# A change to a kernel

A Trainium2 kernel in Tile. Each change is traced through the code before it is run; then its result is given, and at the end why.

## The inputs

From the reference program:

~~~python
kernel_name = 'mk_adj_seq_d4_adj_256_b119c5'
~~~

The reference program's inputs, by name, type and shape:

~~~text
x: float32 [3327, 256]
adj: int32 [3327, 3327]
L0_gnn_Wt: float32 [64, 256]
L0_gnn_bt: float32 [64]
L0_gnn_Wa: float32 [1, 64]
L0_gnn_ba: float32 [1]
L0_gnn_Wp: float32 [256, 64]
L0_gnn_bp: float32 [256]
L0_gnn_gamma: float32 [256]
L0_gnn_beta: float32 [256]
L1_gnn_w_qkv: float32 [256, 768]
L1_gnn_w_proj: float32 [256, 256]
L1_gnn_b_proj: float32 [256]
L1_gnn_w1: float32 [256, 1024]
L1_gnn_b1: float32 [1024]
L1_gnn_w2: float32 [1024, 256]
L1_gnn_b2: float32 [256]
L1_gnn_g1: float32 [256]
L1_gnn_be1: float32 [256]
L1_gnn_g2: float32 [256]
L1_gnn_be2: float32 [256]
L2_gnn_w_qkv: float32 [256, 768]
L2_gnn_w_proj: float32 [256, 256]
L2_gnn_b_proj: float32 [256]
L2_gnn_w1: float32 [256, 1024]
L2_gnn_b1: float32 [1024]
L2_gnn_w2: float32 [1024, 256]
L2_gnn_b2: float32 [256]
L2_gnn_g1: float32 [256]
L2_gnn_be1: float32 [256]
L2_gnn_g2: float32 [256]
L2_gnn_be2: float32 [256]
L3_gnn_w_qkv: float32 [256, 768]
L3_gnn_w_proj: float32 [256, 256]
L3_gnn_b_proj: float32 [256]
L3_gnn_w1: float32 [256, 1024]
L3_gnn_b1: float32 [1024]
L3_gnn_w2: float32 [1024, 256]
L3_gnn_b2: float32 [256]
L3_gnn_g1: float32 [256]
L3_gnn_be1: float32 [256]
L3_gnn_g2: float32 [256]
L3_gnn_be2: float32 [256]
~~~

## The kernel

This version passes the check below. Parts that the changes do not touch are left out, as marked.

~~~python
from contextlib import ExitStack
import concourse.bass as bass
import concourse.tile as tile
from concourse import mybir
from concourse.masks import make_identity
from concourse._compat import with_exitstack
FP = mybir.dt.float32
BF = mybir.dt.bfloat16
I32 = mybir.dt.int32
AF = mybir.ActivationFunctionType
ALU = mybir.AluOpType
AX = mybir.AxisListType
PSUM = bass.MemoryType.PSUM
DRAM = bass.MemoryType.DRAM
P = 128
N = 3327
D = 256
HEADS = 8
HD = D // HEADS
FF = 1024
# ... lines 21 to 26 left out
NB = (N + P - 1) // P
# ... lines 28 to 31 left out
TB = 4
U32 = mybir.dt.uint32
CAPS = [40, 24, 22, 21, 20, 20, 19, 19, 18, 18, 17, 17, 17,
        16, 16, 15, 15, 15, 14, 14, 13, 13, 12, 12, 11, 10]
LMAX = CAPS[0]
# ... lines 37 to 42 left out
NBUF = 10
CB = 4
FAR = 2.0 ** 100
@with_exitstack
def general_path(ctx: ExitStack, tc: tile.TileContext, ins, out: bass.AP):
    nc = tc.nc
    const = ctx.enter_context(tc.tile_pool(name="const", bufs=1))
    dram = ctx.enter_context(tc.tile_pool(name="dram", bufs=1, space=DRAM))
    ps_big = ctx.enter_context(tc.tile_pool(name="ps_big", bufs=2, space=PSUM))
    ps_tr = ctx.enter_context(tc.tile_pool(name="ps_tr", bufs=2, space=PSUM))
    ps_acc = ctx.enter_context(tc.tile_pool(name="ps_acc", bufs=2, space=PSUM))
    small = ctx.enter_context(tc.tile_pool(name="small", bufs=4))
# ... lines 55 to 77 left out
    with tc.tile_pool(name="l0", bufs=1) as l0, tc.tile_pool(name="l0w", bufs=2) as l0w:
# ... lines 79 to 82 left out
        row = l0.tile([1, 3 * D + 2 * H0 + 1], FP, name="row")
        at = {}
# ... lines 85 to 94 left out
        pt = ps_tr.tile([P, TB, P], FP, tag="tr", name="pt_w")
# ... lines 96 to 100 left out
        def over_partitions(name, n):
            t = l0.tile([P, n], FP, name=f"b_{name}")
            ps = ps_acc.tile([P, D], FP, tag="acc", name=f"pb_{name}")
# ... lines 104 to 112 left out
        for blocks in GROUPS:
            g = blocks[0]
            gr = sum(ROWS[i] for i in blocks)
            pb = ps_big.tile([P, 2, 512], FP, tag="big", name=f"px_{g}")
# ... lines 117 to 123 left out
            for j, i in enumerate(blocks):
                r = ROWS[i]
                ps = ps_acc.tile([P, D], FP, tag="acc", name=f"ph_{i}")
# ... lines 127 to 138 left out
        big = [P, NB, H0]
# ... lines 140 to 147 left out
        for i in range(NB):
# ... lines 149 to 157 left out
            for k0 in range(0, NB, 8):
                ks = list(range(k0, min(k0 + 8, NB)))
                pt = ps_tr.tile([P, 8, P], BF, tag="tr", name=f"ptb_{i}_{k0}")
# ... lines 161 to 204 left out
        for i in range(NB):
            r = ROWS[i]
            pt = ps_tr.tile([P, TB, P], FP, tag="tr", name=f"ptn_{i}")
# ... lines 208 to 210 left out
            ps = ps_acc.tile([P, D], FP, tag="acc", name=f"pp_{i}")
# ... lines 212 to 218 left out
    keep = ctx.enter_context(tc.tile_pool(name="keep", bufs=1))
# ... lines 220 to 223 left out
    work = ctx.enter_context(tc.tile_pool(name="work", bufs=2))
# ... lines 225 to 227 left out
    def load_weights(L):
        w = {}
        def get(name):
            return ins[f"L{L}_gnn_{name}"]
# ... lines 232 to 241 left out
        pt = ps_tr.tile([P, TB, P], FP, tag="tr", name=f"ptc_{L}")
# ... lines 243 to 252 left out
    def qkv(L, w, blocks):
# ... lines 254 to 257 left out
        pb = ps_big.tile([P, 2, 512], FP, tag="big", name=f"pn_{L}_{g}")
# ... lines 259 to 267 left out
        for which, dst in ((0, qT), (1, kT)):
            pq = ps_big.tile([P, 2, 512], FP, tag="big", name=f"pq_{L}_{g}_{which}")
# ... lines 270 to 285 left out
    class Block:
        def __init__(self, L, w, i):
# ... lines 288 to 293 left out
            self.den = small.tile([P, HEADS], FP, tag="den", name=f"den_{self.id}")
        def scores(self, h):
            r, i = self.r, self.i
            p0, c = (h % 4) * HD, h // 4
            S = self.S[h] = scp.tile([P, N], FP, tag="S", name=f"S_{self.id}_{h}")
            part = small.tile([P, len(SCH)], FP, tag="part", name=f"part_{self.id}_{h}")
            for n, (c0, cw) in enumerate(SCH):
                pb = ps_big.tile([P, 2, 512], FP, tag="big", name=f"ps_{self.id}_{h}_{n}")
                pb = pb.rearrange("p a b -> p (a b)")
# ... lines 303 to 315 left out
        def values(self, h):
# ... lines 317 to 319 left out
            S = self.S.pop(h)
            def products(ks, sT):
                for j, k in enumerate(ks):
                    nc.tensor.matmul(self.acc[:r, h * HD:(h + 1) * HD], sT[:ROWS[k], j, :r],
                                     v_sb[:ROWS[k], k, h * HD:(h + 1) * HD],
                                     start=(k == 0), stop=(k == NB - 1))
            before = None
            for n, ks in enumerate(GROUPS):
                pt = ps_tr.tile([P, TB, P], FP, tag="tr", name=f"pt_{self.id}_{h}_{n}")
                for j, k in enumerate(ks):
                    nc.tensor.transpose(pt[:ROWS[k], j, :r], S[:r, k * P:k * P + ROWS[k]],
# ... lines 331 to 333 left out
                for j0, j1, kr in ((0, full, P), (full, len(ks), ROWS[-1])):
                    if j1 > j0:
                        copy = nc.scalar.copy if n % 2 == 0 else nc.vector.tensor_copy
                        copy(sT[:kr, j0:j1, :r], pt[:kr, j0:j1, :r])
# ... lines 338 to 343 left out
        def rest(self):
            return [self.project, self.norm, self.up, self.down]
        def project(self):
            r, w = self.r, self.w
            some = small.tile([P, HEADS], FP, tag="some", name=f"some_{self.id}")
            rec = small.tile([P, HEADS], FP, tag="rec", name=f"rec_{self.id}")
            nc.vector.tensor_scalar(some[:r], self.nmax[:r], -NONE_LEFT, None, ALU.is_lt)
            nc.vector.tensor_mul(rec[:r], self.den[:r], some[:r])
            nc.vector.reciprocal(rec[:r], rec[:r])
            nc.vector.tensor_mul(rec[:r], rec[:r], some[:r])
            o = work.tile([P, HEADS, HD], FP, tag="o", name=f"o_{self.id}")
            nc.vector.tensor_mul(o[:r], self.acc[:r].rearrange("p (h d) -> p h d", d=HD),
                                 rec[:r, :, None].to_broadcast([r, HEADS, HD]))
            o = o.rearrange("p h d -> p (h d)")
            pt = ps_tr.tile([P, TB, P], FP, tag="tr", name=f"pto_{self.id}")
            for c in range(2):
                nc.tensor.transpose(pt[:, c, :r], o[:r, c * P:(c + 1) * P], ident[:r, :r])
            oT = work.tile([P, 2, P], FP, tag="oT", name=f"oT_{self.id}")
            nc.vector.tensor_copy(oT[:, :, :r], pt[:, 0:2, :r])
            ps = ps_acc.tile([P, D], FP, tag="acc", name=f"ppr_{self.id}")
            for c in range(2):
                nc.tensor.matmul(ps[:r], oT[:, c, :r], w["w_proj"][:, c, :],
                                 start=(c == 0), stop=False)
            nc.tensor.matmul(ps[:r], ones[0:1, :r], w["b_proj"], start=False, stop=True)
            xi = x_sb[:r, self.i, :]
            nc.vector.tensor_add(xi, xi, ps[:r])
        def norm(self):
# ... lines 371 to 373 left out
            xn = work.tile([P, D], FP, tag="xn", name=f"xf_{self.id}")
            nc.vector.tensor_scalar(xn, xi, mv[:, 0, 0:1], rs[:, 0:1], ALU.subtract, ALU.mult)
            pt = ps_tr.tile([P, TB, P], FP, tag="tr", name=f"ptf_{self.id}")
            for c in range(2):
                nc.tensor.transpose(pt[:, c, :r], xn[:r, c * P:(c + 1) * P], ident[:r, :r])
            self.fT = work.tile([P, 2, P], FP, tag="fT", name=f"fT_{self.id}")
            norm_T(self.fT, pt, self.w["g2"], self.w["be2"], r)
        def up(self):
            r, w = self.r, self.w
            pb = ps_big.tile([P, 2, 512], FP, tag="big", name=f"pu_{self.id}")
            pb = pb.rearrange("p a (b c) -> p (a b) c", c=P)
            for f in range(FF // P):
                for c in range(2):
                    nc.tensor.matmul(pb[:, f, :r], w["w1"][:, c, f * P:(f + 1) * P],
                                     self.fT[:, c, :r], start=(c == 0), stop=(c == 1))
            self.gT = work.tile([P, FF // P, P], FP, tag="gT", name=f"gT_{self.id}")
            for f in range(FF // P):
                nc.scalar.activation(self.gT[:, f, :r], pb[:, f, :r], AF.Gelu_apprx_tanh,
                                     bias=w["b1"][:, f:f + 1])
        def down(self):
            r, w, i = self.r, self.w, self.i
            ps = ps_acc.tile([P, D], FP, tag="acc", name=f"pd_{self.id}")
            for f in range(FF // P):
                nc.tensor.matmul(ps[:r], self.gT[:, f, :r], w["w2"][:, f, :],
                                 start=(f == 0), stop=False)
            nc.tensor.matmul(ps[:r], ones[0:1, :r], w["b2"], start=False, stop=True)
            xi = x_sb[:r, i, :]
            nc.vector.tensor_add(xi, xi, ps[:r])
            if self.L == LAYERS[-1]:
                nc.sync.dma_start(out[i * P:i * P + r, :], xi)
    for L in LAYERS:
        w = load_weights(L)
        for blocks in GROUPS:
            qkv(L, w, blocks)
        late = []
        before = None
        for i in range(NB):
            b = Block(L, w, i)
            for h in range(HEADS):
                scores = b.scores(h)
                if before is not None:
                    pb, ph = before
                    next(scores)
                    next(scores)
                    for _ in pb.values(ph):
                        next(scores, None)
                    if late:
                        late.pop(0)()
                    if ph == HEADS - 1:
                        late = pb.rest()
# ... lines 424 to 427 left out
        for _ in b.values(h):
# ... lines 429 to 432 left out
def kernel_body(ctx: ExitStack, tc: tile.TileContext, ins, out: bass.AP):
    nc = tc.nc
    keep = ctx.enter_context(tc.tile_pool(name="s_keep", bufs=1))
    dram = ctx.enter_context(tc.tile_pool(name="s_dram", bufs=1, space=DRAM))
# ... lines 437 to 444 left out
def sparse_path(ctx, tc, ins, out, dram, flag):
    nc = tc.nc
    const = ctx.enter_context(tc.tile_pool(name="s_const", bufs=1))
    small = ctx.enter_context(tc.tile_pool(name="s_small", bufs=4))
    ident = const.tile([P, P], FP, name="s_ident")
    make_identity(nc, ident)
    ident_bf = const.tile([P, P], BF, name="s_ident_bf")
# ... lines 452 to 454 left out
    ones_bf = const.tile([P, P], BF, name="s_ones_bf")
    nc.vector.memset(ones_bf, 1.0)
# ... lines 457 to 479 left out
    class Norm:
# ... lines 481 to 493 left out
        def turn(self, j, v, work, pb):
            xn = work.tile([P, D], FP, tag="xn", name=f"xn_{self.name}_{j}")
            nc.scalar.activation(xn, v, AF.Identity, bias=self.nm[:, j:j + 1],
                                 scale=self.rs[:, j:j + 1])
            for c in range(2):
                nc.tensor.transpose(pb[c][:, j * P:(j + 1) * P], xn[:, c * P:(c + 1) * P], ident)
        def out(self, dst, pb, gain, shift):
            n = self.n * P
            for c in range(2):
                nc.scalar.activation(dst[:, c, :n], pb[c][:, :n], AF.Identity,
                                     bias=shift[:, c:c + 1], scale=gain[:, c:c + 1])
    def get(L, name):
        return ins[f"L{L}_gnn_{name}"]
    def gains(L, names, pool, ps, tag):
        cols = pool.tile([16, P], FP, tag="cols", name=f"cols{tag}_{L}")
        o, at = 0, {}
        for name in names:
            n = get(L, name).shape[0] // P
            nc.sync.dma_start(cols[o:o + n, :], get(L, name).rearrange("(c p) -> c p", p=P))
            at[name] = (o, n)
            o += n
        pt = ps(f"ptc{tag}_{L}")
        nc.tensor.transpose(pt[:, :o], cols[:o, :], ident[:o, :o])
        pv = pool.tile([P, 16], FP, tag="pv" + tag, name=f"pv{tag}_{L}")
        nc.scalar.copy(pv[:, :o], pt[:, :o])
        return {k: pv[:, a:a + n] for k, (a, n) in at.items()}
    def load_qkv(L, pool, ps):
        w = pool.tile([P, 2, 3 * D], FP, tag="w_qkv", name=f"s_w_qkv_{L}")
        nc.sync.dma_start(w, get(L, "w_qkv").rearrange("(c p) n -> p c n", p=P))
        return {"w_qkv": w, **gains(L, ("g1", "be1"), pool, ps, "a")}
    with tc.tile_pool(name="a", bufs=1) as a, tc.tile_pool(name="aw", bufs=2) as aw, \
            tc.tile_pool(name="a_tp", bufs=2, space=PSUM) as a_tp, \
            tc.tile_pool(name="a_ps", bufs=3, space=PSUM) as a_ps, \
            tc.tile_pool(name="a_acc", bufs=1, space=PSUM) as a_acc:
        def bank(name):
            return a_ps.tile([P, 512], FP, tag="bank", name=name)
        seg_i = a.tile([P, SEG], I32, name="seg_i")
        nc.gpsimd.iota(seg_i, pattern=[[1, SEG]], base=1, channel_multiplier=0)
        seg1 = a.tile([P, SEG], BF, name="seg1")
# ... lines 533 to 541 left out
        tri = a.tile([P, P], BF, name="tri")
# ... lines 543 to 562 left out
        row = a.tile([1, nrow], FP, name="s_row")
        o = 0
        for name, n in (("gamma", D), ("beta", D), ("bp", D), ("bt", H0), ("Wa", H0), ("ba", 1)):
            src = ins[f"L0_gnn_{name}"]
            nc.sync.dma_start(row[:, o:o + n], src if len(src.shape) == 2 else src[None, :])
# ... lines 568 to 572 left out
        nd = LMAX + 1
        deg = a.tile([P, NB], FP, name="deg")
        nc.vector.memset(deg, 0.0)
        lists = a.tile([P, NB, LMAX], FP, name="lists")
        OH = a.tile([P, NB, nd], BF, name="OH")
        rest_tri = a.tile([P, P], BF, name="rest_tri")
        nc.vector.tensor_sub(rest_tri, ones_bf, tri)
        places = a_acc.tile([P, 512], FP, tag="places", name="places")
        class Block:
            def __init__(self, i):
                self.i, self.r = i, ROWS[i]
            def load(self):
# ... lines 585 to 588 left out
                self.abf = aw.tile([P, PADDED], BF, tag="abf", bufs=3, name=f"s_abf_{i}")
# ... lines 590 to 593 left out
            def turn(self, aT):
                i = self.i
                for k0 in range(0, NB, 7):
                    ks = list(range(k0, min(k0 + 7, NB)))
                    pt = a_tp.tile([P, 8, P], BF, tag="tp", name=f"s_ptb_{i}_{k0}")
                    for m, k in enumerate(ks):
                        nc.tensor.transpose(pt[:, m, :], self.abf[:, k * P:(k + 1) * P], ident_bf)
                    nc.scalar.copy(aT[:, k0:k0 + len(ks), :], pt[:, :len(ks), :])
            def candidates(self):
                i = self.i
                v = aw.tile([P, NSEG, SEG], BF, tag="v", name=f"s_v_{i}")
                nc.vector.tensor_mul(v, self.abf.rearrange("p (s c) -> p s c", c=SEG),
                                     seg1[:, None, :].to_broadcast([P, NSEG, SEG]))
# ... lines 607 to 609 left out
            def list(self):
# ... lines 611 to 615 left out
                for k in range(0, LMAX, 8):
                    top = lists[:, i, k:k + 8]
                    nc.vector.max(out=top, in_=c2)
                    if k + 8 < LMAX:
                        nc.vector.match_replace(out=c2, in_to_replace=top, in_values=c2,
                                                imm_value=0.0)
        def setup():
            wtT = a.tile([P, 2, H0], FP, name="s_wtT")
            S.wpT = a.tile([H0, D], FP, name="s_wpT")
            pt, pt2 = bank("s_pt_w"), bank("s_pt_w2")
            for c in range(2):
                nc.tensor.transpose(pt[:, c * H0:(c + 1) * H0], wt_raw[:, c * P:(c + 1) * P],
                                    ident[:H0, :H0])
                nc.tensor.transpose(pt2[:H0, c * P:(c + 1) * P], wp_raw[:, c, :], ident)
            nc.vector.tensor_copy(wtT, pt[:, :2 * H0].rearrange("p (c h) -> p c h", c=2))
            nc.vector.tensor_copy(S.wpT, pt2[:H0, :D])
            brow = a.tile([P, nrow], FP, name="s_brow")
            for c0 in range(0, nrow, 512):
                cw = min(512, nrow - c0)
                pb = bank(f"s_pb_row_{c0}")
                nc.tensor.matmul(pb[:, :cw], ones[0:1, :], row[:, c0:c0 + cw],
                                 start=True, stop=True)
                nc.scalar.copy(brow[:, c0:c0 + cw], pb[:, :cw])
# ... lines 639 to 645 left out
            def x_turn(g):
                blocks = GROUPS[g]
                xT = aw.tile([P, 2, 512], FP, tag="hT", name=f"s_xT_{g}")
                for c in range(2):
                    pb = bank(f"s_px_{g}_{c}")
                    for j, i in enumerate(blocks):
                        nc.tensor.transpose(pb[:, j * P:(j + 1) * P],
                                            x_sb[:, i, c * P:(c + 1) * P], ident)
                    (nc.vector.tensor_copy if c else nc.scalar.copy)(
                        xT[:, c, :len(blocks) * P], pb[:, :len(blocks) * P])
                turned[g] = xT
            def h_of(g):
                blocks, xT = GROUPS[g], turned.pop(g)
                ph = bank(f"s_ph_{g}").rearrange("p (b h) -> p b h", h=H0)
                for j, i in enumerate(blocks):
# ... lines 661 to 663 left out
                full = [j for j, i in enumerate(blocks) if ROWS[i] == P]
                for j0, j1, r in ((0, len(full), P), (len(full), len(blocks), ROWS[-1])):
                    if j1 > j0:
                        i0 = blocks[j0]
                        nc.vector.tensor_add(
                            h_sb[:r, i0:i0 + j1 - j0, :], ph[:r, j0:j1, :],
                            bt_b[:r, None, :].to_broadcast([r, j1 - j0, H0]))
# ... lines 671 to 675 left out
            hs = S.hs = a.tile([P, NB, 3 * H0 + 1], BF, name="s_hs")
# ... lines 677 to 686 left out
            ph = bank("s_phsum")
# ... lines 688 to 692 left out
            nc.scalar.copy(S.hsum, ph[:, :H0])
            nc.vector.tensor_mul(rest, h_sb, wa_b[:, None, :].to_broadcast([P, NB, H0]))
# ... lines 695 to 698 left out
        class Group:
            def __init__(self, g):
# ... lines 701 to 703 left out
                self.pc = a_acc.tile([P, 512], FP, tag="den", name=f"s_pc_{g}")
# ... lines 705 to 712 left out
            def steps(self):
                return [self.copy, self.back, self.soft, self.mix, self.project, self.add,
                        self.norm, self.norm1, self.turn1, lambda: self.qkv(0),
                        lambda: self.qkv(2), self.store]
            def copy(self):
                g, w = self.g, self.n * P
                self.sa = aw.tile([P, 512], FP, tag="sa", bufs=1, name=f"s_sa_{g}")
                self.sc = aw.tile([H0 + 1, 512], FP, tag="sc", bufs=1, name=f"s_sc_{g}")
                nc.scalar.copy(self.sa[:, :w], self.pa[:, :w])
                nc.scalar.copy(self.sc[:, :w], self.pc[:H0 + 1, :w])
            def back(self):
                g, n, b0 = self.g, self.n, self.blocks[0]
                pb = bank(f"s_pback_{g}").rearrange("p (b d) -> p b d", d=P)
                for j in range(n):
                    nc.tensor.matmul(pb[:, j, :H0 + 1], self.sc[:, j * P:(j + 1) * P],
                                     ident[:H0 + 1, :H0 + 1], start=True, stop=False)
                    nc.tensor.matmul(pb[:, j, :H0], self.sa[:, j * P:(j + 1) * P], S.fold,
                                     start=False, stop=True)
                self.acc = aw.tile([P, 4, H0 + 1], FP, tag="acc", bufs=1, name=f"s_acc_{g}")
                nc.scalar.copy(self.acc[:, :n, :], pb[:, :n, :H0 + 1])
            def soft(self):
                g, n, b0 = self.g, self.n, self.blocks[0]
# ... lines 735 to 737 left out
                sg = S.s[:, b0:b0 + n]
                dg = deg[:, b0:b0 + n]
                nc.vector.tensor_copy(dg, self.acc[:, :n, H0])
                top = sv("top")
                nc.vector.tensor_scalar(top, dg, float(LMAX), None, ALU.min)
                nc.vector.tensor_tensor(OH[:, b0:b0 + n, :],
                                        num[:, None, :nd].to_broadcast([P, n, nd]),
                                        top[:, :, None].to_broadcast([P, n, nd]), ALU.is_equal)
                for j in range(n):
                    i = b0 + j
# ... lines 748 to 771 left out
            def mix(self):
                g, n, b0, acc = self.g, self.n, self.blocks[0], self.acc
                m1, m0, tt = self.m1, self.m0, self.tt
                z = aw.tile([P, 4], FP, tag="s_z", bufs=1, name=f"s_z_{g}")[:, :n]
                nc.vector.tensor_mul(z, deg[:, b0:b0 + n], m1)
# ... lines 777 to 784 left out
                nc.vector.tensor_sub(t3, S.hsum[:, None, :].to_broadcast(shape), acc[:, :n, :H0])
                nc.vector.tensor_mul(t3, t3, m0[:, :, None].to_broadcast(shape))
                nc.vector.tensor_mul(nb, acc[:, :n, :H0], m1[:, :, None].to_broadcast(shape))
                nc.vector.tensor_add(nb, nb, t3)
            def project(self):
                g, n = self.g, self.n
                pt = bank(f"s_ptn_{g}")
                for j in range(n):
                    nc.tensor.transpose(pt[:H0, j * P:(j + 1) * P], self.nb[:, j, :], ident)
                nT = aw.tile([H0, 512], FP, tag="nT", bufs=1, name=f"s_nT_{g}")
                nc.scalar.copy(nT[:, :n * P], pt[:H0, :n * P])
                self.ps = []
                for j0 in range(0, n, 2):
                    ps = bank(f"s_pp_{g}_{j0}").rearrange("p (b d) -> p b d", d=D)
                    for j in range(2):
                        nc.tensor.matmul(ps[:, j, :], ones[0:1, :], row[:, 2 * D:3 * D],
                                         start=True, stop=False)
                        nc.tensor.matmul(ps[:, j, :], nT[:, (j0 + j) * P:(j0 + j + 1) * P], S.wpT,
                                         start=False, stop=True)
                    self.ps.append(ps)
            def add(self):
                b0 = self.blocks[0]
                self.n0 = Norm(self.n, f"l0_{self.g}")
                for k, ps in enumerate(self.ps):
                    xg = x_sb[:, b0 + 2 * k:b0 + 2 * k + 2, :]
                    nc.vector.tensor_add(xg, xg, ps)
                for j, i in enumerate(self.blocks):
                    self.n0.stats(j, x_sb[:, i, :])
                self.n0.scale()
            def norm(self):
                self.n1 = Norm(self.n, f"q1_{self.g}")
                for j, i in enumerate(self.blocks):
# ... lines 817 to 821 left out
            def norm1(self):
                for j, i in enumerate(self.blocks):
                    self.n1.stats(j, x_sb[:, i, :])
                self.n1.scale()
            def turn1(self):
                g = self.g
                self.hT = aw.tile([P, 2, 512], FP, tag="hT", name=f"s_hT_{g}")
                pb = [bank(f"s_pn_{g}_{c}") for c in range(2)]
                for j, i in enumerate(self.blocks):
                    self.n1.turn(j, x_sb[:, i, :], aw, pb)
                self.n1.out(self.hT, pb, S.w1["g1"], S.w1["be1"])
            def qkv(self, j0):
                if j0 == 0:
                    self.ql = aw.tile([P, 4, D + LMAX], FP, tag="ql", name=f"ql_{self.g}")
                for j in range(j0, min(j0 + 2, self.n)):
                    i = self.blocks[j]
                    pk, pq = bank(f"s_pk_{i}"), bank(f"s_pq_{i}")
                    for ps, c0, c1 in ((pk, D, 3 * D), (pq, 0, D)):
                        for c in range(2):
                            nc.tensor.matmul(ps[:, :c1 - c0], self.hT[:, c, j * P:(j + 1) * P],
                                             S.w1["w_qkv"][:, c, c0:c1],
                                             start=(c == 0), stop=(c == 1))
                    kvr = aw.tile([P, 2 * D], FP, tag="kvr", name=f"s_kvr_{i}")
                    nc.scalar.copy(kvr, pk)
                    nc.scalar.mul(self.ql[:, j, :D], pq[:, :D], -HD ** -0.5)
                    nc.scalar.dma_start(kv[1][1 + i * P:1 + (i + 1) * P, :2 * D], kvr)
            def store(self):
                n, b0 = self.n, self.blocks[0]
                nc.vector.tensor_copy(self.ql[:, :n, D:].bitcast(I32), lists[:, b0:b0 + n, :])
                rows = t1[b0 * P:(b0 + n) * P, :].rearrange("(b p) c -> p b c", p=P)
                nc.scalar.dma_start(rows[:, :, :D], x_sb[:, b0:b0 + n, :])
# ... lines 853 to 859 left out
        def some(n):
            for _ in range(n):
                if late:
                    late.pop(0)()
        def turn(i):
            if i % 2 == 0:
                pairs[i // 2] = aw.tile([P, NB, 2 * P], BF, tag="aT", name=f"s_aT_{i}")
            c0 = i % 2 * P
            blk[i].turn(pairs[i // 2][:, :, c0:c0 + P])
        def sums(i):
            groups[i // 4].sums(i % 4 // 2, pairs.pop(i // 2))
            if i % 4 == 3 or i == NB - 1:
                late.extend(groups[i // 4].steps())
        blk[0].load()
        for i in range(NB):
# ... lines 875 to 877 left out
            if i == 0:
                S.w1 = load_qkv(1, a, bank)
# ... lines 880 to 890 left out
        before = a.tile([P, nd], FP, name="before")
# ... lines 892 to 903 left out
        nc.vector.tensor_mul(t, OH, more[:, None, :].to_broadcast([P, NB, nd]))
# ... lines 905 to 909 left out
        nc.vector.tensor_copy(wide, rank[:, :, None].to_broadcast(list(wide.shape)))
        nc.scalar.dma_start(kv[1][1:, 2 * D:].rearrange("(b p) c -> p b c", p=P), wide)
        some(1)
        hib = aw.tile([P, NB, NB], BF, tag="abf", bufs=3, name="hib")
        lim = a.tile([P, NB], FP, name="lim")
        nc.vector.tensor_scalar(lim, num[:, :NB], 1.0, float(P), ALU.add, ALU.mult)
        rank_b = rank[:, :, None].to_broadcast([P, NB, NB])
        nc.vector.tensor_tensor(hib, rank_b, lim[:, None, :].to_broadcast([P, NB, NB]), ALU.is_ge)
        hi = a.tile([P, NB], FP, name="hi")
        nc.vector.tensor_reduce(hi, hib, AX.X, ALU.add)
        lo = a.tile([P, NB], BF, name="lo")
        nc.vector.scalar_tensor_tensor(lo, hi, -float(P), rank, ALU.mult, ALU.add)
        num_bf = a.tile([P, P], BF, name="num_bf")
        nc.vector.tensor_copy(num_bf, num)
        some(1)
        oh_lo = aw.tile([P, NB, P], BF, tag="v", name="oh_lo")
        nc.vector.tensor_tensor(oh_lo, num_bf[:, None, :].to_broadcast([P, NB, P]),
                                lo[:, :, None].to_broadcast([P, NB, P]), ALU.is_equal)
        ids = aw.tile([P, NB, 2, NB], BF, tag="abf", bufs=3, name="ids")
        nc.vector.tensor_tensor(hib, num[:, None, :NB].to_broadcast([P, NB, NB]),
                                hi[:, :, None].to_broadcast([P, NB, NB]), ALU.is_equal)
        nc.vector.tensor_mul(ids[:, :, 0, :], hib, num[:, :NB, None].to_broadcast([P, NB, NB]))
        nc.vector.tensor_scalar(ids[:, :, 1, :], hib, part, None, ALU.mult)
        pp = bank("pp_perm")
# ... lines 934 to 943 left out
        full = aw.tile([P, NB, LMAX], FP, tag="v", name="full")
        nc.vector.tensor_scalar(full, lists, 0.0, None, ALU.is_gt)
        cnt = a.tile([P, NB], FP, name="cnt")
        nc.vector.tensor_reduce(cnt, full, AX.X, ALU.add)
        bad = a.tile([P, NB], FP, name="bad")
        nc.vector.tensor_tensor(bad, deg, cnt, ALU.not_equal)
        worst = const.tile([P, 1 + nd], FP, name="worst")
        nc.vector.memset(worst, 0.0)
        nc.vector.tensor_reduce(worst[:, 0:1], bad, AX.X, ALU.add)
        first = [min([b for b in range(NB) if CAPS[b] <= d], default=NB) for d in range(nd)]
        top = a.tile([1, nd], FP, name="top")
        d = 0
        while d < nd:
            e = d
            while e < nd and first[e] == first[d]:
                e += 1
            nc.vector.memset(top[:, d:e], float(P * first[d]))
            d = e
        nc.vector.tensor_tensor(worst[0:1, 1:], more[0:1, :], top, ALU.is_gt)
        nc.vector.tensor_scalar(worst[0:1, 1:2], before[0:1, 0:1], 1.0, None, ALU.is_gt)
    big = ctx.enter_context(tc.tile_pool(name="b1", bufs=1))
    wts = ctx.enter_context(tc.tile_pool(name="b_wts", bufs=1))
    ring = ctx.enter_context(tc.tile_pool(name="b_ring", bufs=NBUF))
    work = ctx.enter_context(tc.tile_pool(name="b_work", bufs=2))
# ... lines 968 to 997 stand in the diff
    def gather_rows(b):
        nc.gpsimd.indirect_dma_start(
# ... lines 1000 to 1016 stand in the diff
        def issue(self):
            if self.issued == len(self.groups):
                return
            L, W = self.L, KVW[self.L]
            b, s0 = self.groups[self.issued]
            self.issued += 1
            while L == 1 and self.rows < min(NB, ORDER.index(b) + 3):
                gather_rows(ORDER[self.rows])
                self.rows += 1
            n = min(GS, CAPS[b] - s0)
            t = ring.tile([P, GS * KVW[1]], FP, tag="kv", name=f"kv_{L}_{b}_{s0}")
            t = t[:, :GS * W].rearrange("p (s c) -> p s c", c=W)
            for s in range(n):
                k = 2 * D + s0 + s
                nc.gpsimd.indirect_dma_start(
# ... lines 1032 to 1049 stand in the diff
                nc.scalar.copy(t2[:, b, 2 * D + s0:2 * D + s0 + n].bitcast(I32), t[:, :n, 2 * D])
        def softmax(self, b):
            L, S = self.L, CAPS[b]
            sc = self.sc[b][:, :S, :]
            mx = small.tile([P, 1], FP, tag="mx", name=f"mx_{L}_{b}")
            nc.vector.tensor_tensor_reduce(
                sc, sc, pad[b][:, :, None].to_broadcast([P, S, HEADS]), 1.0, FAR,
                ALU.add, ALU.min, mx)
            nc.scalar.activation(sc, sc, AF.Exp, bias=mx, scale=-1.0)
        def weights(self, b):
            L, S = self.L, CAPS[b]
            sc = self.sc[b][:, :S, :]
# ... lines 1062 to 1068 stand in the diff
            n = min(GS, S - s0)
            t = self.tiles.pop((b, s0))
            if s0 == 0:
                while len(self.po) > 1:
                    self.short.pop(0)()
                self.po[b] = ps_o.tile([P, 512], FP, tag="o", name=f"po_{L}_{b}")
            v = t[:, :n, D:2 * D].rearrange("p s (h d) -> p s h d", d=HD)
# ... lines 1076 to 1082 stand in the diff
                                 start=(s0 + s == 0), stop=(s0 + s + 2 >= S),
                                 skip_group_check=True)
            self.issue()
            if s0 + GS >= S:
                self.short += self.block(b)
        def block(self, b):
            L, w, c = self.L, self.w, {}
            x = t2[:, b, :D]
            chunk = CHUNK[b]
            if b == chunk[0]:
                self.n2 = Norm(len(chunk), f"f{L}_{b}")
# ... lines 1094 to 1102 stand in the diff
                        nc.tensor.matmul(pt[:, k * P:(k + 1) * P], c["o"][:, k0:k0 + P], ident,
# ... lines 1104 to 1124 stand in the diff
            n = len(blocks) * P
            b0 = blocks[0]
            x = [t2[:, b, :D] for b in blocks]
            js = range(len(blocks))
            c = {}
            def both(*fs):
                return lambda: [f() for f in fs]
# ... lines 1132 to 1138 stand in the diff
                return one.tile([P, 2, CB * P], FP, tag="hT", name=f"{tag}T_{L}_{b0}")
            def to_hT(key, tag, gain, shift):
                c["hT"] = cols(tag)
                c[key].out(c["hT"], c[tag], gain, shift)
            def up(f):
                c["pu", f] = bank(f"pu_{L}_{b0}_{f}")
                for e in range(2):
                    nc.tensor.matmul(c["pu", f][:, :n], w["w1"][:, e, f * P:(f + 1) * P],
                                     c["hT"][:, e, :n], start=(e == 0), stop=(e == 1))
            def gelu(f):
                g = c["gT", f] = work.tile([P, CB * P], FP, tag="gT", bufs=4,
                                           name=f"gT_{L}_{b0}_{f}")
                nc.scalar.activation(g[:, :n], c.pop(("pu", f))[:, :n], AF.Gelu_apprx_tanh,
# ... lines 1152 to 1170 stand in the diff
                        nc.tensor.transpose(pb[:, k:k + P], c["yT"][:, e, j * P:(j + 1) * P], ident)
            def add(j):
                k = j % 2 * D
                nc.vector.tensor_add(x[j], x[j], c["pd", j // 2 * 2][:, k:k + D])
                if nxt is not None:
                    if j == 0:
                        c["n1"] = Norm(len(blocks), f"n{L}_{b0}")
# ... lines 1178 to 1184 stand in the diff
                                         nxt["w_qkv"][:, e, c0:c1], start=(e == 0), stop=(e == 1))
            def keep(j):
                b = blocks[j]
                kvr = work.tile([P, 2 * D], FP, tag="kvr", name=f"kvr_{L}_{b}")
                nc.scalar.copy(kvr, c["pk", j])
                nc.scalar.mul(t2[:, b, D:2 * D], c["pq", j][:, :D], -HD ** -0.5)
                nc.scalar.dma_start(kv[L + 1][b * P:(b + 1) * P, :], kvr)
            def store(j):
                b = blocks[j]
                r = ROWS[b]
                nc.gpsimd.indirect_dma_start(
                    out=out, in_=t2[:r, b, :D], in_offset=None,
                    out_offset=bass.IndirectOffsetOnAxis(ap=perm[:r, b:b + 1].bitcast(U32), axis=0))
            def at(cost, *fs):
                return (cost, lambda: [f() for f in fs])
            c["n2"] = n2
            k = n / 512
# ... lines 1202 to 1217 stand in the diff
            if nxt is not None:
                steps += [at(2, lambda: c["n1"].scale()), *(at(2, t) for t in turns("n1", "n")),
                          at(2, lambda: to_hT("n1", "n", nxt["g1"], nxt["be1"])),
                          at(3, lambda: qkv(0))]
                for j in js:
                    fs = [lambda j=j: keep(j)]
                    if j + 1 < len(blocks):
                        fs.append(lambda j=j: qkv(j + 1))
                    steps.append(at(3, *fs))
            else:
# ... lines 1228 to 1242 stand in the diff
            def value():
                if todo[0][1] == 0:
# ... lines 1245 to 1261 stand in the diff
                value()
                self.some()
            self.rate = 4.0
            while self.short or self.long:
                self.some()
    w = load_rest(1)
    for L in LAYERS:
        nxt = load_qkv(L + 1, wts, bank) if L < LAYERS[-1] else None
        Layer(L, w, nxt).run()
        if nxt is not None:
            w = load_rest(L + 1)
    total = const.tile([P, 1], FP, name="total")
    nc.vector.tensor_scalar(least, least, 1e30, None, ALU.is_gt)
    nc.vector.tensor_reduce(total, least, AX.X, ALU.add)
    nc.vector.tensor_add(worst[:, 0:1], worst[:, 0:1], total)
    pw = bank("pw_flag")
    nw = worst.shape[1]
    nc.tensor.matmul(pw[:, :nw], ones, worst, start=True, stop=True)
    nc.vector.tensor_reduce(total[0:1, :], pw[0:1, :nw], AX.X, ALU.add)
    nc.vector.tensor_scalar(total[0:1, :], total[0:1, :], 0.0, None, ALU.is_gt)
    nc.vector.tensor_copy(flag, total[0:1, :])
_L0 = ["Wt", "bt", "Wa", "ba", "Wp", "bp", "gamma", "beta"]
_LN = ["w_qkv", "w_proj", "b_proj", "w1", "b1", "w2", "b2", "g1", "be1", "g2", "be2"]
_INS = ["x", "adj"] + [f"L0_gnn_{n}" for n in _L0] + [f"L{i}_gnn_{n}" for i in (1, 2, 3) for n in _LN]
# ... lines 1286 to 1302 left out
~~~

## The check

Each version is built for the chip and then run in the instruction-level simulator with its race detector on. The run must end, and the outputs must be finite and agree with the reference within bounds. A version can fail by a data race, a semaphore race, a deadlock, NaN or inf, wrong values, a read of memory that it has not written, or a refusal by the build. The simulator fills memory that was never written with NaN and refuses most reads of bytes that still belong to an earlier tile. Tile gives a tile its slot at its first write; tiles of one tag take their slots in the order in which the code first writes them, while other ready work may be reordered; a deadlock over slots is found when the kernel is built. The race detector takes semaphore waits and drains, with what follows from them, as order. Queue order serves between TensorE's matmuls and transposes, except in the row-tile case below; on another engine it does not order a compute instruction's write after an earlier compute instruction's read, whatever the distance. It also counts as data races, when nothing orders them, two engines on one PSUM bank and 32-partition quadrant, reads included; two matmuls from different row tiles of one tiling mode into one bank and quadrant; and two Pool instructions in which different Q7 cores both read or both write the same 16 partitions, the cores being counted from each operand's start partition. A wait on an engine's compute instruction covers its earlier compute instructions. Most reads of SBUF or PSUM bytes last written under another tensor's name are refused, padding included.

## Change 1, to the kernel above

~~~diff
--- before.py
+++ after.py
@@ -968,30 +968,37 @@
     one = ctx.enter_context(tc.tile_pool(name="b_one", bufs=1))
     ps_o = ctx.enter_context(tc.tile_pool(name="b_ps_o", bufs=2, space=PSUM))
     ps_y = ctx.enter_context(tc.tile_pool(name="b_ps_y", bufs=2, space=PSUM))
-    ps_r = ctx.enter_context(tc.tile_pool(name="b_ps_r", bufs=1, space=PSUM))
-    ps_b = ctx.enter_context(tc.tile_pool(name="b_ps_b", bufs=3, space=PSUM))
+    ps_b = ctx.enter_context(tc.tile_pool(name="b_ps_b", bufs=2, space=PSUM))
+    ps_q = ctx.enter_context(tc.tile_pool(name="b_ps_q", bufs=1, space=PSUM))
+    q2 = ps_q.tile([P, 2, D], FP, name="q2")
+    w2 = ps_q.tile([P, 2, D], FP, name="w2")
     t2 = big.tile([P, NB, T1W], FP, name="t2")
     pads = big.tile([P, sum(CAPS)], BF, name="pads")
     pad = [pads[:, sum(CAPS[:b]):sum(CAPS[:b + 1])] for b in range(NB)]
     least = big.tile([P, HEADS], FP, name="least")
     nc.vector.memset(least, 0.0)
-    bp3 = big.tile([96, D], BF, name="bp3")
-    nc.vector.memset(bp3, 0.0)
+    bias3 = big.tile([96, 2, D], BF, name="bias3")
+    nc.vector.memset(bias3, 0.0)
     def bank(name):
         return ps_b.tile([P, 512], FP, tag="b", name=name)
+    def ybank(name):
+        return ps_y.tile([P, 512], FP, tag="y", name=name)
     def load_rest(L):
         w = gains(L, ("g2", "be2", "b1", "b2"), wts, bank, "b")
         for name, c, n in (("w_proj", 2, D), ("w1", 2, FF), ("w2", 8, D)):
             w[name] = wts.tile([P, c, n], FP, tag=name, name=f"s_{name}_{L}")
             nc.sync.dma_start(w[name], get(L, name).rearrange("(c p) n -> p c n", p=P))
         room = work.tile([P, 2 * D], FP, tag="kvr", name=f"s_row_{L}")
-        row, part3 = room[:96, :D], room[:96, D:D + D // 2].bitcast(BF)
+        part3 = work.tile([P, 2 * D], FP, tag="kvr", name=f"s_part_{L}")[:96, :D].bitcast(BF)
+        row = room[:96, :]
         nc.vector.memset(row, 0.0)
         for p in (0, 32, 64):
-            nc.sync.dma_start(row[p:p + 1, :], get(L, "b_proj")[None, :])
+            for k, name in enumerate(("b_proj", "b2")):
+                nc.sync.dma_start(row[p:p + 1, k * D:(k + 1) * D], get(L, name)[None, :])
         for p in (0, 32, 64):
             nc.vector.tensor_copy(part3, row)
-            nc.vector.tensor_copy(bp3[p:p + 1, :], part3[p:p + 1, :])
+            nc.vector.tensor_copy(bias3[p:p + 1, :, :].rearrange("p a b -> p (a b)"),
+                                  part3[p:p + 1, :])
             if p < 64:
                 nc.vector.tensor_sub(row, row, part3)
         return w
@@ -1000,17 +1007,19 @@
             out=t2[:, b, :], out_offset=None, in_=t1,
             in_offset=bass.IndirectOffsetOnAxis(ap=perm[:, b:b + 1].bitcast(U32), axis=0))
     ORDER = [b for k in range(NB // 2) for b in (NB - 1 - k, k + 1)][:NB - 1] + [0]
-    CHUNK = {}
-    for k, b in enumerate(ORDER):
-        first = k // CB * CB
-        CHUNK[b] = ORDER[first:first + CB]
+    CHUNK, at = {}, 0
+    for n in [CB - 1] + [CB] * ((NB - CB - 2) // CB) + [2, 1]:
+        for b in ORDER[at:at + n]:
+            CHUNK[b] = ORDER[at:at + n]
+        at += n
+    assert at == NB
     slots = {b: [(b, s) for s in range(0, CAPS[b], GS)] for b in ORDER}
     class Layer:
         def __init__(self, L, w, nxt):
             self.L, self.w, self.nxt = L, w, nxt
             self.groups = [g for b in ORDER for g in slots[b]]
             self.issued = 0
-            self.tiles, self.sc, self.po = {}, {}, {}
+            self.tiles, self.sc, self.wp, self.q, self.po = {}, {}, {}, {}, {}
             self.rows = 0
             self.short, self.long = [], []
             self.rate = self.credit = 0.0
@@ -1032,18 +1041,21 @@
                     out=t[:, s, :], out_offset=None, in_=kv[L],
                     in_offset=bass.IndirectOffsetOnAxis(ap=t2[:, b, k:k + 1].bitcast(U32), axis=0))
             self.tiles[b, s0] = t
+        def take_q(self, b):
+            self.q[b] = q2[:, ORDER.index(b) % 2, :]
+            nc.scalar.copy(self.q[b], t2[:, b, D:2 * D])
         def scores(self, b, s0):
             L, S = self.L, CAPS[b]
             n = min(GS, S - s0)
             t = self.tiles[b, s0]
             if s0 == 0:
-                self.sc[b] = work.tile([P, LMAX, HEADS], FP, tag="sc", bufs=3, name=f"sc_{L}_{b}")
+                self.sc[b] = work.tile([P, LMAX, HEADS], FP, tag="sc", name=f"sc_{L}_{b}")
                 if L == 1:
                     nc.vector.tensor_scalar(pad[b],
                                             t2[:, b, 2 * D:2 * D + S].bitcast(I32),
                                             0.0, FAR, ALU.is_equal, ALU.mult)
             k = t[:, :n, :D]
-            nc.vector.tensor_mul(k, k, t2[:, b, None, D:2 * D].to_broadcast([P, n, D]))
+            nc.vector.tensor_mul(k, k, self.q[b][:, None, :].to_broadcast([P, n, D]))
             nc.vector.tensor_reduce(self.sc[b][:, s0:s0 + n, :],
                                     k.rearrange("p s (h d) -> p s h d", d=HD), AX.X, ALU.add)
             if L == 1:
@@ -1062,7 +1074,11 @@
             den = small.tile([P, HEADS], FP, tag="den", name=f"den_{L}_{b}")
             nc.vector.tensor_reduce(den, sc.rearrange("p s h -> p h s"), AX.X, ALU.add)
             nc.vector.reciprocal(den, den)
-            nc.vector.tensor_mul(sc, sc, den[:, None, :].to_broadcast([P, S, HEADS]))
+            wp = self.wp[b] = sc
+            if S * HEADS <= D:
+                wp = w2[:, ORDER.index(b) % 2, :S * HEADS]
+                wp = self.wp[b] = wp.rearrange("p (s h) -> p s h", h=HEADS)
+            nc.vector.tensor_mul(wp, sc, den[:, None, :].to_broadcast([P, S, HEADS]))
             nc.vector.tensor_max(least, least, den)
         def values(self, b, s0):
             L, S = self.L, CAPS[b]
@@ -1076,7 +1092,7 @@
             vw = work.tile([P, GS * D], FP, tag="vw", bufs=3, name=f"vw_{L}_{b}_{s0}")
             nc.vector.tensor_mul(
                 vw[:, :n * D].rearrange("p (s h d) -> p s h d", h=HEADS, d=HD), v,
-                self.sc[b][:, s0:s0 + n, :, None].to_broadcast([P, n, HEADS, HD]))
+                self.wp[b][:, s0:s0 + n, :, None].to_broadcast([P, n, HEADS, HD]))
             for s in range(0, n, 2):
                 m = min(2, n - s) * D
                 nc.tensor.matmul(self.po[b][:, :m], ident, vw[:, s * D:s * D + m],
@@ -1094,9 +1110,9 @@
             n2 = self.n2
             def copy():
                 c["o"] = work.tile([P, 2 * D], FP, tag="o", name=f"o_{L}_{b}")
-                nc.scalar.copy(c["o"], self.po.pop(b))
+                nc.scalar.copy(c["o"], self.po[b])
             def turn():
-                pt = c["pt"] = bank(f"pto_{L}_{b}")
+                pt = self.po[b]
                 for k in range(2):
                     for h in range(2):
                         k0 = h * D + k * P
@@ -1104,21 +1120,22 @@
                                          start=(h == 0), stop=(h == 1))
             def copy_T():
                 c["oT"] = work.tile([P, 2 * P], FP, tag="oT", name=f"oT_{L}_{b}")
-                nc.scalar.copy(c["oT"], c["pt"][:, :2 * P])
+                nc.scalar.copy(c["oT"], self.po[b][:, :2 * P])
             def project():
-                ps = c["ps"] = ps_r.tile([P, 512], FP, tag="r", name=f"ppr_{L}_{b}")
-                nc.tensor.matmul(ps[:, :D], ones_bf[:96, :], bp3, start=True, stop=False)
+                ps = self.po[b][:, D:]
+                nc.tensor.matmul(ps, ones_bf[:96, :], bias3[:, 0, :], start=True, stop=False)
                 for k in range(2):
-                    nc.tensor.matmul(ps[:, :D], c["oT"][:, k * P:(k + 1) * P], w["w_proj"][:, k, :],
+                    nc.tensor.matmul(ps, c["oT"][:, k * P:(k + 1) * P], w["w_proj"][:, k, :],
                                      start=False, stop=(k == 1))
             def add():
-                nc.vector.tensor_add(x, x, c["ps"][:, :D])
+                nc.vector.tensor_add(x, x, self.po.pop(b)[:, D:])
                 n2.stats(chunk.index(b), x)
                 if b == chunk[-1]:
                     self.long += self.chunk(chunk, n2)
                     at = ORDER.index(b) + 1
                     turns = sum(len(slots[i]) for i in ORDER[at:at + CB])
-                    self.rate = sum(cost for cost, _ in self.long) / max(turns - 2, 1)
+                    turns = 5 if at == NB - 1 else turns - 2
+                    self.rate = sum(cost for cost, _ in self.long) / max(turns, 1)
             return [copy, turn, copy_T, project, lambda: None, add]
         def chunk(self, blocks, n2):
             L, w, nxt = self.L, self.w, self.nxt
@@ -1132,7 +1149,7 @@
             def turns(key, tag):
                 def turn(j):
                     if j == 0:
-                        c[tag] = [bank(f"p{tag}_{L}_{b0}_{k}") for k in range(2)]
+                        c[tag] = [ybank(f"p{tag}_{L}_{b0}_{k}") for k in range(2)]
                     c[key].turn(j, x[j], work, c[tag])
                 return [both(*(lambda j=j: turn(j) for j in js[k:k + 2])) for k in js[::2]]
             def cols(tag):
@@ -1152,19 +1169,27 @@
                                      bias=w["b1"][:, f:f + 1])
             def down(f):
                 if f == 0:
-                    c["py"] = [ps_y.tile([P, 512], FP, tag="y", name=f"py_{L}_{b0}_{k}")
-                               for k in range(2)]
+                    c["py"] = [ybank(f"py_{L}_{b0}_{k}") for k in range(min(len(blocks), 2))]
                 g = c.pop(("gT", f))
+                last = f == FF // P - 1
+                if len(blocks) == 1:
+                    py = c["pd", 0] = c["py"][0]
+                    nc.tensor.matmul(py[:, :D], g[:, :P], w["w2"][:, f, :], start=(f == 0),
+                                     stop=False)
+                    if last:
+                        nc.tensor.matmul(py[:, :D], ones_bf[:96, :], bias3[:, 1, :], start=False,
+                                         stop=True)
+                    return
                 for e in range(2):
                     nc.tensor.matmul(c["py"][e][:, :n], w["w2"][:, f, e * P:(e + 1) * P],
-                                     g[:, :n], start=(f == 0), stop=(f == FF // P - 1))
+                                     g[:, :n], start=(f == 0), stop=last)
             def shift():
                 c["yT"] = cols("y")
                 for e in range(2):
                     nc.scalar.activation(c["yT"][:, e, :n], c["py"][e][:, :n], AF.Identity,
                                          bias=w["b2"][:, e:e + 1])
             def back(j0):
-                pb = c["pd", j0] = bank(f"pd_{L}_{b0}_{j0}")
+                pb = c["pd", j0] = ybank(f"pd_{L}_{b0}_{j0}")
                 for j in js[j0:j0 + 2]:
                     for e in range(2):
                         k = (j - j0) * D + e * P
@@ -1178,7 +1203,8 @@
                     c["n1"].stats(j, x[j])
             def qkv(j):
                 b = blocks[j]
-                pk, pq = c["pk", j], c["pq", j] = bank(f"pk_{L}_{b}"), bank(f"pq_{L}_{b}")
+                room = bank if j % 2 else ybank
+                pk, pq = c["pk", j], c["pq", j] = room(f"pk_{L}_{b}"), room(f"pq_{L}_{b}")
                 for ps, c0, c1 in ((pk, D, 3 * D), (pq, 0, D)):
                     for e in range(2):
                         nc.tensor.matmul(ps[:, :c1 - c0], c["hT"][:, e, j * P:(j + 1) * P],
@@ -1202,16 +1228,16 @@
             steps = [at(2, n2.scale), *(at(2, t) for t in turns("n2", "f")),
                      at(2, lambda: to_hT("n2", "f", w["g2"], w["be2"]))]
             F = FF // P
-            for f in range(F + 3):
-                fs = []
-                if 0 <= f - 2 < F:
-                    fs.append(lambda f=f: gelu(f - 2))
-                if 0 <= f - 3 < F:
-                    steps.append(at(2 * k, *fs, lambda f=f: down(f - 3)))
-                    fs = []
-                if f < F or fs:
-                    steps.append(at(2 * k, *fs, *([lambda f=f: up(f)] if f < F else [])))
-            steps += [at(1.5, shift), at(1.5, lambda: back(0))]
+            for f in range(F + 2):
+                fs = [lambda f=f: up(f)] if f < F else []
+                if 0 <= f - 1 < F:
+                    fs.append(lambda f=f: gelu(f - 1))
+                if fs:
+                    steps.append(at(2 * k, *fs))
+                if f > 1:
+                    steps.append(at(2 * k, lambda f=f: down(f - 2)))
+            if len(blocks) > 1:
+                steps += [at(1.5, shift), at(1.5, lambda: back(0))]
             if len(blocks) > 2:
                 steps.append(at(1.5, lambda: back(2)))
             steps += [at(1, lambda j=j: add(j)) for j in js]
@@ -1228,15 +1254,17 @@
                 steps += [at(1, lambda j=j: store(j)) for j in js]
             return steps
         def some(self):
-            for _ in range(2 if len(self.short) > 6 else 1):
-                if self.short:
-                    self.short.pop(0)()
+            if self.short:
+                self.short.pop(0)()
             self.credit = min(self.credit + self.rate, 8.0)
             while self.long and self.credit > 0:
                 cost, step = self.long.pop(0)
                 self.credit -= cost
                 step()
+            if self.short:
+                self.short.pop(0)()
         def run(self):
+            self.take_q(ORDER[0])
             for _ in range(NBUF):
                 self.issue()
             todo, wait = [], {}
@@ -1245,17 +1273,18 @@
                     self.weights(todo[0][0])
                 self.values(*todo.pop(0))
             for k, b in enumerate(ORDER):
-                while k > 2 and todo and todo[0][0] == ORDER[k - 3]:
-                    value()
                 for g in slots[b]:
                     self.scores(*g)
+                    if g == slots[b][-1]:
+                        self.softmax(b)
+                        if k + 1 < NB:
+                            self.take_q(ORDER[k + 1])
                     for i in wait:
                         wait[i] += 1
-                    for _ in range(2 if len(todo) > NBUF // 2 else 1):
+                    for _ in range(2 if len(todo) > NBUF // 2 or b == 0 else 1):
                         if todo and wait[todo[0][0]] > 1:
                             value()
                     self.some()
-                self.softmax(b)
                 todo += slots[b]
                 wait[b] = 0
             while todo:
~~~

### Trace

1. Hunks in order.
   - Pools: `ps_r` goes, `ps_b` drops from 3 to 2, and `ps_q` (bufs 1) holds `q2` and `w2`, each [128, 2, 256] fp32.
   - `bp3` becomes `bias3` [96, 2, 256] bf16. `ybank` is added. `load_rest` uses two `kvr` tiles.
   - `CHUNK` gets sizes 3, 4…, 2, 1.
   - `take_q` copies `t2[:, b, D:2 * D]` into half of `q2`. `scores` reads that, and tag `sc` drops from 3 to 2 buffers.
   - `weights` writes `w2` where it fits, and `values` reads `self.wp`.
   - `block` reuses `po[b]` for the turn and the projection, and pops it in `add`.
   - `chunk` uses tag `y` for turns, `pd` and even `qkv`. A one-block `down` writes the product directly. The up/gelu/down steps are reordered.
   - `some` and `run` change: `take_q(ORDER[0])` comes first, softmax moves into the group loop, and the k-3 guard is removed.

2. PSUM space. Old: 2 + 2 + 1 + 3 = 8 banks. New: `ps_o` 2, `ps_y` 2, `ps_b` 2, `q2` 1, `w2` 1 = 8. `q2` is 2·256·4 = 2048 bytes, one bank. The Trainium skill's PSUM page gives 8 banks of 2 KiB per partition, so this fits exactly.

3. Biases. `row` is [96, 512] fp32. `part3` is `[:96, :D]` fp32 bitcast to [96, 512] bf16. The DMAs fill columns 0–255 with `b_proj` and 256–511 with `b2`, after `memset(row, 0.0)` has covered the other rows. `bias3` is zeroed, and its rows 0, 32 and 64 receive the three parts. The two `kvr` tiles match the two slots of `work`. Shapes agree: `ones_bf[:96, :]` against `bias3[:, 0, :]` gives [128, 256].

4. Chunks. NB = ceil(3327/128) = 26. The sizes are 3, then (26 − 6)//4 = 5 fours, then 2 and 1: 3 + 20 + 3 = 26, so `assert at == NB` holds. `ORDER` is 25, 1, 24, 2, …, 14, 12, 13, 0. The last chunk is block 0 alone.

5. `take_q` and `q2`. Who writes `t2[:, ORDER[0], D:2 * D]` before the first read? In `run` the order is `self.take_q(ORDER[0])`, then `for _ in range(NBUF): self.issue()`. For layer 1, block 25 of `t2` is filled by `gather_rows(b)`, whose indirect DMA has `out=t2[:, b, :]`. Its only printed call is in `issue`: `while L == 1 and self.rows < min(NB, ORDER.index(b) + 3): gather_rows(ORDER[self.rows])`.
   - `__init__` sets `self.rows = 0` and its printed lines gather nothing. The hunks show that constructor whole, up to `self.rate = self.credit = 0.0`, the line just before `def issue`.
   - Could something else write `t2` earlier? `t2 = big.tile([P, NB, T1W], FP, name="t2")` is followed by `pads`, `least` and `bias3`. Memsets are present for `least` and `bias3`, and none for `t2`.
   - The other writers of `t2` run later: the index copy `nc.scalar.copy(t2[:, b, 2 * D + s0:...` in `scores`, `add`, and `keep`.
   - `w = load_rest(1)` and `load_qkv(L + 1, wts, bank)` precede the first `run` and touch no byte of `t2`.
   - `t1`, the DRAM source, was written in the first phase by `store`, but that is a different tensor.

6. First trip with numbers. L = 1, `ORDER[0]` = 25, `ORDER.index(25) % 2` = 0. ScalarE is asked for `nc.scalar.copy(q2[:, 0, :], t2[:, 25, 256:512])`. No instruction traced before it writes any byte of `t2`. The gather for blocks 25, 1 and 24 is traced one statement later, in the first `issue()`. Tile builds its dependencies from the order in which the code is traced, so that gather becomes a write after this read, not its producer. The read therefore meets bytes nobody wrote as `t2`: either never written, or left by tiles of the closed pools `a` and `aw`. The suspicion is confirmed for layer 1.

7. Do other blocks and layers share this? Block 1's `take_q` runs after block 25's last scores. By then the first `issue()` has gathered `self.rows < min(26, 0 + 3)`, so indices 0–2 are there, and later ones run ahead of the scores. In layers 2 and 3 `keep` has written `t2[:, b, D:2 * D]` in the preceding layer, and `run` drains `self.long` before returning. Only the first call of layer 1 is exposed.

8. `q2` and `w2` reuse. `take_q(k + 1)` follows the last scores of k, and overwrites the half of k − 1, whose scores are traced. `weights(k)` follows every value of k − 1 in `todo` order, so the half of k − 2 is free. S·8 ≤ 192 for all blocks but block 0, where 320 > 256 leaves `wp = sc`. Each VectorE product takes one PSUM input and one from SBUF, within the limit of one that the skill's PSUM page states.

9. Tag `sc` with two slots: is `weights(k-2)` traced before the first score of k? `GS` is left out. `NBUF` = 10 tiles must hold block 0's 40 neighbours, which suggests 4. Groups then run 3, 6, 3, 6, …, 4, 5, …, 4, 10. Block 1 (6 groups) gets its weights at the second group of block 24. Block 24's weights come within block 2, with `todo` at 6 and draining. A middle trip enters a 4-group block with 5 queued, leaves 2, and adds 4; the next 5 groups take all six. Each weights call comes in time.

10. `po[b]`. `values` empties `short` while `len(self.po) > 1`, so the older block's `add`, its last reader, is traced before a third tile takes a slot. `turn` overwrites columns 0–255 after `copy` read all 512. `project` opens its own group in columns 256–511 after the turn groups stopped, so the `first_mm` clearing in the skill's PSUM page hits no open sum.

11. Tag `y`. Two turn banks are read by `to_hT` before the `py` pair; `shift` reads those before `pd`; the adds read `pd` before the next turns. `up(f)` comes before `gelu(f - 1)`, with two `b` slots, so the slot of f − 1 is read before `up(f + 1)`. The one-block `down` gives g.T @ w2 plus `b2`, which `add(0)` reads at columns 0–255.

12. Weighing. The pool counts, the chunks and the slot reuse hold. The one fault is certain on every schedule: the first `take_q` of layer 1 reads `t2` block 25 before any gather of it exists in the program. The printed fact is a read of memory without an earlier writer. The forecast is a refused read of unwritten or foreign bytes.

Verdict before the run: it reads memory that it has not written, or goes out of bounds (chance of passing: 4 in 100).

### Result

The version read memory that it had not written, or went out of bounds.

~~~text
RuntimeError: Attempt to read data for sbuf tensor t2_4630 (id: 547) accessed memory that's potentially conflicting with
  - s_brow_303 (line 632, id: 43)
  - s_hs_466 (line 676, id: 52)
~~~

## Trying a fix

Step 6 found this: the refused read of `t2_4630` (id 547) is layer 1's `self.take_q(ORDER[0])`. Its bytes still belong to `s_brow_303` (line 632, id 43) and `s_hs_466` (line 676, id 52), tiles of the closed pool `a`. The copy must follow the first `issue()`.

~~~diff
--- before.py
+++ after.py
@@ -1265,7 +1265,7 @@
                 self.short.pop(0)()
         def run(self):
-            self.take_q(ORDER[0])
             for _ in range(NBUF):
                 self.issue()
+            self.take_q(ORDER[0])
             todo, wait = [], {}
             def value():
~~~

The first `issue()` gathers blocks 25, 1 and 24 into `t2`, so the moved copy has a traced producer and still precedes the first `scores`. Later `take_q` calls already follow their gathers, and layers 2 and 3 read what `keep` wrote. No space or slot count changes. The remaining risk is a second fault hidden behind the first, in the two `sc` slots, the reuse of `po`, or the reordered use of tags `y` and `b`. Chance of passing: 86 in 100.

The patched version passed the check.

The run confirms that the copy for block 25, placed behind the `issue()` loop, reads gathered data; the patched version was not run on a chip. The patch cures the fault: the copy now waits for the gather that fills its row. It gives up no part of the change, and no other printed `take_q` call needs mending. The pass showed no second fault in the `sc`, `po`, `y` or `b` slots.

## Why change 1 failed

The deciding rule is the check's: most reads of bytes last written under another tensor's name are refused, and this copy's read is one of them. Tile builds dependencies from accesses in traced order, so a gather traced after a copy cannot feed it. Before the change, `scores` read `t2` directly, and every `scores` call was traced after the `NBUF` calls of `issue()`.

A chip would be harmed (not run). `q2[:, 0, :]` would hold stale phase-one data, and no later copy refills that half before the scores of block 25, since the next writer of it is the `take_q` for block 24. The attention of block 25 in layer 1 would come out wrong.

The trace in hindsight. Right, by the real cause. Steps 5 and 6 decided it: they found `gather_rows` as the source of the row, traced after the read, and step 6 foresaw bytes left by closed pools.

One step is false. Step 8 says "Each VectorE product takes one PSUM input and one from SBUF"; the product in `weights` reads `sc` and `den`, both in SBUF, and for all blocks but block 0 only writes PSUM, in `w2`. The limit of one PSUM input still holds.

Step 9 guessed `GS` as 4 from left-out lines; with that value its counts recompute. The patched version passed, so the parts that steps 2, 4 and 8 to 11 discuss brought no failure in the check. The forecast named no second fault, and none showed.

To carry over. When a change adds a read of a tile or moves one earlier, find the traced call that fills the bytes read and confirm that it precedes the read on the first trip of the first layer, not only on later trips.
